# A change to a kernel

A Trainium2 kernel in raw Bass. Each change is traced through the code before it is run; then its result is given, and at the end why.

## The inputs

From the reference program:

~~~python
kernel_name = 'mk_flamingo_gated_d2_seqx_r8_30edf2'
~~~

The reference program's inputs, by name, type and shape:

~~~text
x: float32 [8, 256, 256]
ctx_1024: float32 [8, 64, 128]
g_xattn: float32 [2]
g_ffn: float32 [2]
L0_xattn_Wq: float32 [256, 2048]
L0_xattn_Wk: float32 [128, 2048]
L0_xattn_Wv: float32 [128, 2048]
L0_xattn_Wo: float32 [2048, 256]
L0_xattn_gq: float32 [128]
L0_xattn_gk: float32 [128]
L0_ffn_router_weight: float32 [64, 256]
L0_ffn_e_bias: float32 [64]
L0_ffn_w_gate: float32 [64, 256, 88]
L0_ffn_w_up: float32 [64, 256, 88]
L0_ffn_w_down: float32 [64, 88, 256]
L0_ffn_sh_gate: float32 [256, 88]
L0_ffn_sh_up: float32 [256, 88]
L0_ffn_sh_down: float32 [88, 256]
L1_xattn_Wq: float32 [256, 256]
L1_xattn_bq: float32 [256]
L1_xattn_Wk: float32 [128, 256]
L1_xattn_bk: float32 [256]
L1_xattn_Wv: float32 [128, 256]
L1_xattn_bv: float32 [256]
L1_xattn_Wkv_dca: float32 [128, 512]
L1_xattn_bkv_dca: float32 [512]
L1_xattn_qn_w: float32 [16]
L1_xattn_qn_b: float32 [16]
L1_xattn_kn_w: float32 [16]
L1_xattn_kn_b: float32 [16]
L1_xattn_kn_dca_w: float32 [16]
L1_xattn_kn_dca_b: float32 [16]
L1_xattn_Wo: float32 [256, 256]
L1_xattn_bo: float32 [256]
L1_ffn_gate_weight: float32 [8, 256]
L1_ffn_gate_up_weights: float32 [8, 352, 256]
L1_ffn_down_weights: float32 [8, 256, 176]
L1_ffn_shared_gate_up: float32 [704, 256]
L1_ffn_shared_down: float32 [256, 352]
~~~

## The kernel

This version passes the check below. Parts that the changes do not touch are left out, as marked.

~~~python
from contextlib import ExitStack
import concourse.bass as bass
from concourse import mybir
F32 = mybir.dt.float32
F32R = mybir.dt.float32r
I32 = mybir.dt.int32
ACT = mybir.ActivationFunctionType
ALU = mybir.AluOpType
AX = mybir.AxisListType
P = 128
B, SQ, DIM = 8, 256, 256
SKV, CDIM = 64, 128
T = B * SQ
NT = T // P
G = 4
NG = NT // G
C = DIM // P
# ... lines 18 to 28 left out
EPS0 = 1e-5
# ... lines 30 to 35 left out
class RingEnd:
    def __init__(self, ring):
        self.ring, self.base, self.even, self.k = ring, 0, 0, 0
    def at(self, before, each=0, i=0):
        assert each % 2 == 0
        self.base, self.even, self.k = before + each * i, before % 2, 0
# ... lines 42 to 54 left out
    def evacuated(self, eng, back=1):
        eng.wait_ge(self.ring.free, self.base + self.k - back + 1)
    def skip(self, n):
        self.k += n
class Chain:
    def __init__(self, eng, sem):
        self.eng, self.sem, self.base, self.k = eng, sem, 0, 0
    def at(self, base):
        self.base, self.k = base, 0
# ... lines 64 to 67 left out
    def wait(self, k=None):
        self.eng.wait_ge(self.sem, self.base + (self.k if k is None else k))
def flamingo(nc, a, out, stages=4):
    with ExitStack() as ctx:
# ... lines 72 to 105 left out
        before = sb("before", [P, 8, 8])
# ... lines 107 to 290 left out
        Q_PREP, Q_STEP = 4, 20
        S_PREP, S_STEP = 8, 16
        T_PREP, T_STEP = 8, 16
        T_HEADS = 8
        Q2, S2, T2 = Q_STEP * NG, S_PREP + S_STEP * NG, T_STEP * NG
        QR, SR, TR, TRF = 2, 2, 4, 3
        Q3, S3, T3 = Q2 + QR * NG, S2 + SR * NG, T2 + TR * NG + 3
# ... lines 298 to 306 left out
        def _(sp):
# ... lines 308 to 334 left out
            for e in done1.values():
# ... lines 336 to 362 left out
            def next_context(i):
                sp.wait_ge(t_ring.full, T4 + 1 if i is first_group else T4 + TF + TA * (i - 1) + 1)
                sp.dma_start(ctx_rows[:], ctx_d[(i + 1) * P:(i + 2) * P, :] if i is first_group else
                             ctx_d[bass.ds((i + 1) * P, P), :]).then_inc(ctx_loaded, 16)
            first_group = 0
# ... lines 368 to 384 left out
        def _(pool):
# ... lines 386 to 415 left out
            def scatter(i, q):
                pool.wait_ge(y_ready, 4 * i + q + 1)
                for e in range(2):
                    if not (i is first_step and q == 0):
# ... lines 420 to 451 left out
            first_group = 0
            def key_blocks(i):
                pool.wait_ge(t_ring.free, T4 + TA * i + (2 if i is first_group else 4))
# ... lines 455 to 464 left out
        def _(dve):
            qr = q_ring.end()
# ... lines 467 to 492 left out
            def row_stats(i):
                dve.sem_inc(wait_done, 1)
                for j in range(G):
                    ch.add(dve.bn_stats(stats[:, j, :], x[:, G * i + j, :]))
                ch.wait()
                dve.sem_inc(wait_done, 1)
                for j in range(G):
                    ch.add(dve.bn_aggr(mv[:, j, :], stats[:, j, :]))
                ch.wait()
# ... lines 502 to 505 left out
            def row_apply(i):
                for j in range(G):
                    dve.tensor_scalar(xn[:, j, :], x[:, G * i + j, :], mv[:, j, 0:1], rstd[:, j:j + 1],
                                      ALU.subtract, ALU.mult).then_inc(xn_ready, 1)
            def normed(i, eps):
                row_stats(i)
                row_roots(eps)
                row_apply(i)
            NORMED_CHAIN = 2 * G + 1 + ROOT_CHAIN
            def keys_in():
                for g in range(4):
                    dve.tensor_copy(ksb[:, 4 * g:4 * g + 4, :], qr.read(dve)[:].rearrange(
                        "p (h d) -> p h d", h=4)).then_inc(q_ring.free, 1)
            def key_squares(par):
                ksq = raw[:, par, 0:2, :].rearrange("p j (h d) -> p (j h) d", d=D0)
                qr.evacuated(dve)
# ... lines 522 to 526 left out
            def key_scale():
                ch.add(dve.tensor_scalar(kstat[:, 0, :], kstat[:, 0, :], 1.0 / D0, EPS0, ALU.mult, ALU.add))
# ... lines 529 to 533 left out
            def residual(m, j, i=None, gate=0, one_bank=False):
                dve.wait_ge(o_full, G * m + j + 1)
                i = m if i is None else i
# ... lines 537 to 543 left out
            def softmax_pieces(i, par):
# ... lines 545 to 553 left out
                def shift(j):
                    dve.tensor_tensor(tile(j), tile(j), over(small[:, j, 0, 0:H0]), ALU.subtract).then_inc(shifted, 1)
                def sums(j):
                    dve.wait_ge(exp_done, G * i + j + 1)
                    dve.sem_inc(wait_done, 1)
                    ch.add(dve.tensor_reduce(small[:, j, 1, 0:H0], tile(j), AX.X, ALU.add))
                    ch.wait()
                    ch.add(dve.reciprocal(small[:, j, 1, 0:H0], small[:, j, 1, 0:H0]))
                    ch.wait()
                def divide(j, before):
                    if before is not None:
                        dve.wait_ge(t_ring.full, before)
                    dve.tensor_tensor(prob.rearrange("p (h k) -> p h k", h=H0), tile(j),
                                      over(small[:, j, 1, 0:H0]), ALU.mult).then_inc(attn_ready, 1)
                return by_norm, maximum, shift, sums, divide
            dve.wait_ge(x_loaded, 16)
            normed(0, EPS0)
            keys_in()
            dve.wait_ge(gqk_loaded, 32)
            dve.scalar_tensor_tensor(out=gscale[:], in0=gqk[:, 0:1], scalar=float(D0) ** -0.5,
                                     in1=gqk[:, 1:2], op0=ALU.mult, op1=ALU.mult).then_inc(gqk_ready, 1)
            key_squares(1)
            key_scale()
            assert ch.k == PREP_CHAIN
            def split_tokens(i):
                dve.wait_ge(xnT_rounded, i + 1)
                dve.tensor_tensor(xnT_rest[:], xnT[:], xnT_top[:], ALU.subtract).then_inc(xnT_ready, 1)
            split_tokens(0)
            for g in range(4):
                dve.wait_ge(wq_rounded, g + 1)
                w = slice(512 * g, 512 * (g + 1))
                dve.tensor_tensor(wq_lo[:, :, w], wq[:, :, w], wq_hi[:, :, w], ALU.subtract).then_inc(wq_split, 1)
            def step(i, first_, last):
                qr.at(Q_PREP, Q_STEP, i)
                ch.at(PREP_CHAIN + STEP_CHAIN * i - (0 if first_ else SOFT_CHAIN))
                by_norm, maximum, shift, sums, divide = softmax_pieces(i - 1, (i + 1) % 2)
                t0 = T_PREP + T_STEP * i - T_HEADS + (0 if last else 2)
                def out(j):
                    residual(i - 1, j, one_bank=True)
                pieces = {0: (by_norm, 0, maximum, 0), 1: (shift, 0, by_norm, 1), 2: (maximum, 1, shift, 1),
                          3: (sums, 0), 4: (divide, 0), 5: (sums, 1), 6: (divide, 1, by_norm, 2),
                          7: (maximum, 2, shift, 2, out, 0), 8: (by_norm, 3, maximum, 3), 9: (sums, 2),
                          10: (divide, 2, out, 1), 11: (shift, 3), 13: (sums, 3), 14: (divide, 3, out, 2)}
                if not first_:
                    dve.wait_ge(s_ring.free, S_PREP + S_STEP * (i - 1) + 8)
                for h in range(H0):
                    dve.tensor_copy(qT[:, h % 3, :], qr.read(dve)[:]).then_inc(q_ring.free, 1)
                    if not first_:
                        run = pieces.get(h, ())
                        for piece, j in zip(run[0::2], run[1::2]):
                            if piece is divide:
# ... lines 605 to 622 stand in the diff
                if not last:
                    key_scale()
# ... lines 625 to 630 stand in the diff
            step(0, True, False)
# ... lines 632 to 638 stand in the diff
                for half in range(2):
                    dve.wait_ge(s_ring.free, S2 + SR * i + half + 1)
                    h = slice(half * 2 * P, (half + 1) * 2 * P)
                    at = sh_h[:, i, h]
                    dve.tensor_tensor(at, sh_g[:, h], qr.read(dve)[0:I0, 0:2 * P],
                                      ALU.mult).then_inc(q_ring.free, 1)
            dve.wait_ge(s_ring.free, S_PREP + S_STEP * (NG - 1) + 8)
            by_norm, maximum, shift, sums, divide = softmax_pieces(NG - 1, (NG - 1) % 2)
            T_LAST = T2 - T_HEADS + TRF
            for j in range(G):
                by_norm(j)
                maximum(j)
                shift(j)
                if j:
                    sums(j - 1)
# ... lines 654 to 661 stand in the diff
            def tiles(v, n=E0):
                return v.rearrange("p (j e) -> p j e", j=G)
            def group_max(dst, v):
                return dve.tensor_reduce(dst, v.rearrange("p (g e) -> p g e", e=8), AX.X, ALU.max)
            def wide(v, n=8):
                return v.unsqueeze(2).to_broadcast([P, v.shape[1], n])
            def by8(v):
                return v.rearrange("p (g e) -> p g e", e=8)
            def rank_below(dst, v, count, t0, t1):
                a0 = v.unsqueeze(2).to_broadcast([P, G, 8, 8])
                a1 = v.unsqueeze(3).to_broadcast([P, G, 8, 8])
                r0, r1 = (t.rearrange("p (j g k) -> p j g k", j=G, g=8) for t in (t0, t1))
                ch.add(dve.tensor_tensor(r0, a0, a1, ALU.is_gt))
                ch.add(dve.tensor_tensor(r1, a0, a1, ALU.is_ge))
                ch.wait()
                ch.add(dve.tensor_tensor(r1, r1, before[:].unsqueeze(1).to_broadcast([P, G, 8, 8]), ALU.mult))
                ch.wait()
                ch.add(dve.tensor_tensor(t0, t0, t1, ALU.max))
                ch.wait()
                ch.add(dve.tensor_reduce(t1[:, 0:8 * G], by8(t0), AX.X, ALU.add))
                ch.wait()
                ch.add(dve.tensor_scalar(dst, t1[:, 0:8 * G], count - 0.5, None, ALU.is_lt))
                ch.wait()
            dve.wait_ge(r_const, 3)
            dve.wait_ge(r_loaded, 64)
            dve.wait_ge(zeroed, 16 * (NA + 1))
            ROUTE_CHAIN = NORMED_CHAIN + 22 + 2 * G
            ROUTE_BASE = PREP_CHAIN + STEP_CHAIN * NG - KEY_CHAIN
            def route(i, last):
                ch.at(ROUTE_BASE + ROUTE_CHAIN * i)
# ... lines 692 to 699 stand in the diff
                m = part[10]
                m1, cnt, m2, dup, gs, gm = (m[:, 32 * n:32 * n + 32] for n in range(6))
                top, sums = part[11][:, 0:32], part[11][:, 32:32 + G]
                ch.add(dve.tensor_tensor(tiles(sc), tiles(sig), e_bias[:].unsqueeze(1).to_broadcast([P, G, E0]),
                                         ALU.add))
                ch.wait()
                ch.add(group_max(m1, sc))
                ch.wait()
                ch.add(dve.tensor_tensor(by8(eq), by8(sc), wide(m1), ALU.is_equal))
                ch.wait()
                ch.add(dve.tensor_reduce(cnt, by8(eq), AX.X, ALU.add))
                ch.add(dve.scalar_tensor_tensor(out=oth, in0=eq, scalar=-FAR, in1=sc, op0=ALU.mult, op1=ALU.add))
                ch.wait()
                ch.add(group_max(m2, oth))
                ch.add(dve.tensor_scalar(dup, cnt, 1.5, 1.0, ALU.is_ge, ALU.subtract))
                ch.wait()
                ch.add(dve.scalar_tensor_tensor(out=dup, in0=dup, scalar=FAR, in1=m1, op0=ALU.mult, op1=ALU.add))
                ch.wait()
                ch.add(dve.tensor_tensor(m2, m2, dup, ALU.max))
                ch.wait()
                ch.add(dve.tensor_tensor(gs, m1, m2, ALU.add))
                ch.wait()
                rank_below(gm, gs.rearrange("p (j g) -> p j g", j=G), 4, t0, t1)
                ch.add(dve.tensor_tensor(by8(msk), by8(sc), wide(gm), ALU.mult))
                ch.wait()
                dve.sem_inc(wait_done, 1)
                for j in range(G):
                    ch.add(dve.max(top[:, 8 * j:8 * j + 8], tiles(msk)[:, j, :]))
                ch.wait()
                dve.sem_inc(wait_done, 1)
                for j in range(G):
                    ch.add(dve.match_replace(tiles(rep)[:, j, :], top[:, 8 * j:8 * j + 8], tiles(msk)[:, j, :],
                                             -FAR))
                ch.wait()
                ch.add(dve.tensor_tensor(sel, rep, msk, ALU.not_equal))
                ch.wait()
                ch.add(dve.tensor_tensor(t0, sel, sig, ALU.mult))
                ch.wait()
                ch.add(dve.tensor_reduce(sums, tiles(t0), AX.X, ALU.add))
                if i is not first_group:
                    dve.wait_ge(t_ring.free, T2 + TRF + TR * i)
                dve.tensor_tensor(keys2[:, :, i // (NG // 2), :], tiles(sel), key_base[:, G * i:G * (i + 1)].unsqueeze(
                    2).to_broadcast([P, G, E0]), ALU.mult).then_inc(key_ready, 1)
                ch.wait()
                if i > 1:
                    dve.wait_ge(table_stored[i % 2], 16 * (i // 2))
                ch.add(dve.tensor_scalar(sums, sums, 1e-20, None, ALU.add))
                ch.wait()
                ch.add(dve.reciprocal(sums, sums))
                ch.wait()
                dve.scalar_tensor_tensor(out=xw[:, i % 2, :, DIM:ROW], in0=tiles(t0), scalar=2.5,
                                         in1=sums.unsqueeze(2).to_broadcast([P, G, E0]), op0=ALU.mult,
                                         op1=ALU.mult).then_inc(rows_ready, 1)
                if i is first_group:
                    residual(NG - 1, G - 1, one_bank=True)
                    dve.wait_ge(o_read, 2 + NT)
                assert last or ch.k == ROUTE_CHAIN
            ch.at(ROUTE_BASE)
            ch.add(dve.memset(keys2, 0.0))
            ch.wait()
            ROUTE_BASE += 1
            first_group = 0
            route(first_group, False)
            for i in range(1, NG - 1):
                route(i, False)
            route(NG - 1, True)
            sl = Chain(dve, slot_chain)
            dve.wait_ge(t_ring.free, T2 + TR * NG)
            def largest(dst, src):
                for r in range(CAP // 8):
                    sl.add(dve.max(dst[:, 8 * r:8 * r + 8], src))
                    sl.wait()
                    if r < CAP // 8 - 1:
                        sl.add(dve.match_replace(src, dst[:, 8 * r:8 * r + 8], src, 0.0))
                        sl.wait()
            largest(cand[:], keyT[:])
            dve.drain().then_inc(slots_ready, 1)
            lr = t_ring.end()
            lr.at(T2 + TR * NG)
            dve.tensor_copy(lists[:], lr.read(dve)[:, 0:2 * E0]).then_inc(t_ring.free, 1)
            lr.evacuated(dve)
            dve.tensor_scalar(taken[:], lists[:, 0:E0], 0.0, None, ALU.is_gt).then_inc(list_step, 1)
            dve.tensor_scalar(keep[:], lr.read(dve)[:, 0:E0], spare[:, 0:1], float(CAP), ALU.add,
                              ALU.is_lt).then_inc(t_ring.free, 1)
            lr.evacuated(dve)
            dve.tensor_tensor(late[:], lists[:, E0:2 * E0], keep[:], ALU.mult).then_inc(list_step, 1)
            dve.tensor_copy(slotsT[:], lr.read(dve)[:, 0:E0]).then_inc(t_ring.free, 1)
            dve.wait_ge(t_ring.free, T3)
            sl.add(dve.tensor_scalar(part[0][:, 0:E0], slotsT[:], -1.0, float(K0 * T), ALU.mult, ALU.add))
            sl.add(dve.tensor_scalar(part[1][:, 0:E0], slotsT[:], 0.0, None, ALU.is_equal))
            sl.wait()
            sl.add(dve.tensor_copy(src_idx[:], part[0][:, 0:E0]))
            sl.add(dve.tensor_tensor(part[1][:, 0:E0], part[1][:, 0:E0], spare[:], ALU.mult))
            sl.wait()
            sl.add(dve.tensor_scalar(src_idx[:], src_idx[:], 3, None, ALU.logical_shift_right))
            sl.wait()
            sl.add(dve.tensor_tensor(dst_idx[:], src_idx[:], part[1][:, 0:E0], ALU.add))
# ... lines 797 to 801 left out
            def experts(i, last):
                qr.at(Q3, 4, i)
                for q in range(4):
# ... lines 805 to 807 left out
                    b = qr.read(dve)
                    dve.tensor_tensor(act_h[:, q % 2, :], act_g[:, q % 2, :], b[0:I0, 0:2 * P],
                                      ALU.mult).then_inc(q_ring.free, 1)
                    if i is not first_step:
# ... lines 812 to 836 left out
            def project_keys(par):
                b = qr.read(dve)[:].rearrange("p (s h d) -> p s h d", s=2, h=H1)
                bias = bkv1[:].rearrange("p (s h d) -> p s h d", s=2, h=H1)
                def values(o, bt, v_):
                    rows = slice(o * SKV, (o + 1) * SKV)
                    return dve.tensor_tensor(
                        v_blocks[rows, par, bt, :, o, :], v_[rows].rearrange("p (q o) d -> p q o d", o=2)[:, :, o, :],
                        bias[rows, 1].rearrange("p (q o) d -> p q o d", o=2)[:, :, o, :], ALU.add)
                for o in range(2):
                    values(o, o, b[:, 1])
                dve.tensor_tensor(qk1[:, G * H1:QK, :], b[:, 0], bias[:, 0], ALU.add).then_inc(q_ring.free, 1)
                b = qr.read(dve)[:, 0:DIM].rearrange("p (h d) -> p h d", h=H1)
                values(0, 1, b)
                values(1, 0, b).then_inc(q_ring.free, 1)
            def project_queries():
                for half in range(2):
                    dve.tensor_tensor(
                        qk1[:, 2 * half * H1:2 * (half + 1) * H1, :].rearrange("p (j h) d -> p j (h d)", j=2),
                        qr.read(dve)[:].rearrange("p (j n) -> p j n", j=2),
# ... lines 856 to 911 left out
            def attention(i, norm, last):
                ch.at(ATT_BASE + FRONT_CHAIN + NORMED_CHAIN + ATT_CHAIN * i)
                qr.at(Q4 + QA, QA, i)
# ... lines 915 to 940 left out
                if not last:
                    row_stats(norm)
                    row_roots(EPS0)
# ... lines 944 to 946 left out
                if not last:
                    row_apply(norm)
# ... lines 949 to 958 left out
            qr.at(Q4)
# ... lines 960 to 984 left out
            normed(0, EPS0)
            add_up(1)
            dve.wait_ge(acc_used, 2 * NA)
            row_stats(1)
            add_up(2)
            project_queries()
            row_roots(EPS0)
            deviation(2, 0, G * H1)
            scale_queries()
            row_apply(1)
# ... lines 995 to 1034 left out
            def products(i, j, before=None):
                for p in range(5):
                    if before is not None and p in (2, 4):
                        split_products(i, before, (0, 1) if p == 2 else (2, 3))
                    dve.wait_ge(s_ring.free, S5 + SM * i + 5 * j + p + 1)
                    b = qr.read(dve)
# ... lines 1041 to 1048 left out
            def mixture(i, last):
                ch.at(MIX_BASE + MIX_CHAIN * i)
                qr.at(Q5, QM, i)
                tr.at(T5 + TMF, TM, i)
                products(i, 0)
                if i is first_mixture:
                    split_down()
                if not last:
                    row_stats(i + 1)
                products(i, 1, 0)
                if not last:
                    row_roots(EPS0)
                residual(3 * NG + i, 0, i, 3)
                if not last:
                    row_apply(i + 1)
# ... lines 1064 to 1087 left out
        def _(act):
            sr, tr, qr = s_ring.end(), t_ring.end(), q_ring.end()
# ... lines 1090 to 1106 left out
            def values_in(p0, p1):
                for p in range(p0, p1):
                    b = sr.read(act)
                    lo = vw[0:SKV, :, p, :]
                    act.activation(lo, b[0:SKV, :].rearrange("p (b n) -> p b n", b=2), ACT.Copy)
                    act.activation(vw[SKV:P, 0, p, :], b[SKV:P, DIM:2 * DIM], ACT.Copy)
                    act.activation(vw[SKV:P, 1, p, :], b[SKV:P, 0:DIM], ACT.Copy).then_inc(s_ring.free, 1)
            def exponential(i, j, par):
                act.wait_ge(shifted, G * i + j + 1)
                v = raw[:, par, j, :]
                act.activation(v, v, ACT.Exp).then_inc(exp_done, 1)
            def attn_out(j):
                for g in range(2):
                    act.activation(attnT[:, j % 2, 4 * g:4 * g + 4, :], tr.read(act)[:].rearrange(
                        "p (h t) -> p h t", h=4), ACT.Copy).then_inc(t_ring.free, 1)
            def tokens_in():
                for c in range(C):
                    b = tr.read(act)
                    act.activation(xnT_top[:, c, :], b[:], ACT.Copy)
                    act.activation(xnT[:, c, :], b[:], ACT.Copy).then_inc(t_ring.free, 1)
                act.drain().then_inc(xnT_rounded, 1)
            def fold_in(half):
                for p in range(4 * half, 4 * half + 4):
                    act.activation(wvo[:, 2 * p:2 * p + 2, :], sr.read(act)[:].rearrange("p (o n) -> p o n", o=2),
                                   ACT.Copy).then_inc(s_ring.free, 1)
            context_in(0)
            tokens_in()
            act.wait_ge(gates_loaded, 32)
            act.activation(gates[:], gates[:], ACT.Tanh).then_inc(gates_ready, 1)
            fold_in(0)
            act.wait_ge(wq_loaded, 16)
            for g in range(4):
                w = slice(512 * g, 512 * (g + 1))
                act.activation(wq_hi[:, :, w], wq[:, :, w], ACT.Copy).then_inc(wq_rounded, 1)
            act.wait_ge(gqk_ready, 1)
            keys_in()
            fold_in(1)
            def step(i, first_, last):
                qr.at(Q_PREP, Q_STEP, i)
                sr.at(S_PREP - (0 if first_ else 4), S_STEP, i)
                tr.at(T_PREP - (0 if first_ else T_HEADS), T_STEP, i)
                def scores_out(pair):
                    b = sr.read(act)
                    act.activation(raw[:, i % 2, :, 2 * pair * SKV:2 * (pair + 1) * SKV],
                                   b[:].rearrange("p (j n) -> p j n", j=G), ACT.Copy).then_inc(s_ring.free, 1)
                exps, outs = {2: 0, 3: 1, 8: 2, 12: 3}, {5: 0, 8: 1, 12: 2, 15: 3}
                for h in range(H0):
                    qr.skip(1)
                    qr.evacuated(act)
                    act.activation(q2_hi[:, h % 3, :], qT[:, h % 3, :], ACT.Square)
                    if not (first_ and h < 2):
                        act.wait_ge(q2_split, H0 * i + h - 1)
                    act.activation(q2[h % 2], qT[:, h % 3, :], ACT.Square).then_inc(q2_ready, 1)
                    if not first_ and h < 2:
                        values_in(4 + 2 * h, 6 + 2 * h)
                    if not last and h == 4:
                        context_in((i + 1) % 2)
                    if not first_ and h in outs:
                        attn_out(outs[h])
                    if not first_ and h in exps:
                        exponential(i - 1, exps[h], (i + 1) % 2)
                    if h >= 3 and h % 2:
                        scores_out((h - 3) // 2)
# ... lines 1170 to 1206 stand in the diff
                    route_front(i + 1)
                rows = slice(half * E0, (half + 1) * E0)
                act.activation(keyT[rows, bass.ds(G * P * (i - half * (NG // 2)), G * P)], tr.read(act)[rows, :],
                               ACT.Copy).then_inc(t_ring.free, 1)
            for i in range(NG):
                route(i, i // (NG // 2), i == NG - 1)
            def transposed(q):
                act.activation(xgT[:, q % 2], tr.read(act)[:].rearrange(
                    "p (e c t) -> p e c t", e=2, c=C), ACT.Copy).then_inc(t_ring.free, 1)
            def experts(i, last):
                tr.at(T3 + 1, 4, i)
                sr.at(S3, 4, i)
                for q in range(4):
                    act.activation(act_g[:, q % 2, :], sr.read(act)[0:I0, 0:2 * P],
                                   ACT.Silu).then_inc(s_ring.free, 1)
                    if not (last and q == 3):
                        transposed(q + 1)
            tr.at(T3)
            transposed(0)
            with act.Fori(0, NQ - 1) as i:
                experts(i, False)
            experts(NQ - 1, True)
            def front(i, alone=False):
                b = tr.read(act)
                for kind, (lo, hi) in enumerate(((0, MAIN), (MAIN, SKV))):
                    dst = ctx1T[:, kind, :].rearrange("p (b k) -> p b k", b=3)
                    src = b[:, 0:P].rearrange("p (b k) -> p b k", b=2)
                    act.activation(dst[:, 0:2, lo:hi], src[:, :, lo:hi], ACT.Copy)
                    ins = act.activation(dst[:, 2, lo:hi], src[:, 0, lo:hi], ACT.Copy)
                ins.then_inc(t_ring.free, 1)
                if not alone:
                    tokens1_in()
            def tokens1_in():
                for c in range(C):
                    act.activation(xnT[:, c, :], tr.read(act)[:], ACT.Copy).then_inc(t_ring.free, 1)
            def squares(i, lo=0, hi=QK):
                act.wait_ge(q_ring.free, Q4 + QA * i + (QA if lo == 0 else 2))
                act.activation(qk1_sq[:, lo:hi, :], qk1[:, lo:hi, :], ACT.Square).then_inc(q1_squared, 1)
            def keys1_in():
                src = tr.read(act)[:, 0:C * P].rearrange("p (n k) -> p n k", k=SKV)
                dst = k1T[:].rearrange("p c (b k) -> p (c b) k", b=2)
                for n, (lo, hi) in enumerate(((0, MAIN), (MAIN, SKV))):
                    ins = act.activation(dst[:, :, lo:hi], src[:, :, lo:hi], ACT.Identity,
                                         scale=norm_cols[:, 2 + 2 * n:3 + 2 * n], bias=norm_cols[:, 3 + 2 * n:4 + 2 * n])
                ins.then_inc(t_ring.free, 1)
            def queries1_in():
                for c in range(C):
                    act.activation(q1T[:, c, :], tr.read(act)[:], ACT.Identity, scale=norm_cols[:, 0:1],
                                   bias=norm_cols[:, 1:2]).then_inc(t_ring.free, 1)
            def scores_in(i):
                for j in range(G):
                    for c in range(C):
                        act.activation(soft[:, j, c * 512:(c + 1) * 512], sr.read(act)[:], ACT.Copy,
# ... lines 1260 to 1272 left out
            def attention(i, last):
                sr.at(S4 + SA, SA, i)
                tr.at(T4 + TF, TA, i)
                def exponential(j):
                    act.wait_ge(shifted, NT + 2 * (G * i + j) + 2)
                    act.activation(soft[:, j, :], soft[:, j, :], ACT.Exp).then_inc(exp_done, 1)
                def attn_out(j):
                    for g in range(2):
                        act.activation(attnT[:, j % 2, 4 * g:4 * g + 4, :], tr.read(act)[:].rearrange(
                            "p (h t) -> p h t", h=4), ACT.Copy).then_inc(t_ring.free, 1)
# ... lines 1283 to 1288 left out
                exponential(0)
                exponential(1)
# ... lines 1291 to 1295 left out
                attn_out(0)
                exponential(2)
                if last:
                    round_weights(0)
                exponential(3)
                if last:
                    round_weights(1)
                attn_out(1)
# ... lines 1304 to 1308 left out
                attn_out(2)
                context_out(1)
                attn_out(3)
# ... lines 1312 to 1324 left out
            sr.at(S4)
# ... lines 1326 to 1336 left out
            def mixture(i, last):
                sr.at(S5, SM, i)
                tr.at(T5 + TMF, TM, i)
                def silu(j, before=None):
                    for p in range(5):
                        if before is not None and p in (2, 4):
                            act_out(before, (0, 1) if p == 2 else (2, 3))
                        b = sr.read(act)
# ... lines 1345 to 1360 left out
                if i is first_mixture:
# ... lines 1362 to 1377 left out
        def _(pe):
            qr, sr, tr = q_ring.end(), s_ring.end(), t_ring.end()
# ... lines 1380 to 1383 left out
            def keys():
                for g in range(4):
                    pe.matmul(qr.fill(pe)[:], ctxK[:], wk[:, 512 * g:512 * (g + 1)],
# ... lines 1387 to 1394 left out
            def fold(half):
# ... lines 1396 to 1398 left out
                for p in range(4 * half, 4 * half + 4):
                    b = sr.fill(pe)
# ... lines 1401 to 1404 left out
            def values(par, p0, p1):
                for p in range(p0, p1):
                    b = sr.fill(pe)
                    for o in range(2):
                        mm = pe.matmul(b[:, o * DIM:(o + 1) * DIM], ctxV[:, par, o * SKV:o * SKV + P],
                                       wvo[:, 2 * p + o, :], start=True, stop=True)
                    mm.then_inc(s_ring.full, 1)
            def transpose_xn(m, settled=True):
                pe.wait_ge(xn_ready, G * (m + 1))
                for c in range(C):
                    b = tr.fill(pe)
                    for j in range(G):
                        mm = pe.transpose(b[:, j * P:(j + 1) * P], xn[:, j, c * P:(c + 1) * P], ident[:])
                    mm.then_inc(t_ring.full, 1)
                if settled:
                    tr.evacuated(pe)
            pe.wait_ge(const_ready, 2)
            context_in(0)
            tr.evacuated(pe)
# ... lines 1424 to 1437 left out
            def output(i, j, later=0):
                tr.evacuated(pe, 1 + later)
                pe.wait_ge(o_read, G * i + j + 2)
                for p in range(8):
                    mm = pe.matmul(o_banks[0][:, 0:DIM], attnT[:, j % 2, p, :], vw[:, j // 2, p, :],
                                   start=(p == 0), stop=(p == 7))
                mm.then_inc(o_full, 1)
            def step(i, first_, last):
                qr.at(Q_PREP, Q_STEP, i)
                sr.at(S_PREP - (0 if first_ else 4), S_STEP, i)
                tr.at(T_PREP - (0 if first_ else T_HEADS), T_STEP, i)
                pe.wait_ge(xnT_ready, i + 1)
                s_bank = [None]
                def scores(h, done):
                    qr.evacuated(pe, done - h)
                    pe.wait_ge(q2_split, H0 * i + h + 1)
                    place = [(h ^ 1) if j >= 2 else h for j in range(G)]
                    for half in range(2):
                        at, row = slice(half * 2 * P, (half + 1) * 2 * P), place[2 * half]
                        for n, v in enumerate((q2_hi, q2_lo)):
                            mm = pe.matmul(n_bank[0:H0, at], band_r[:, H0 - 1 - row:2 * H0 - 1 - row],
                                           v[:, h % 3, at], start=(h == half == n == 0),
                                           stop=(h == H0 - 1 and half == n == 1))
                    if h == H0 - 1:
                        mm.then_inc(q_norm, 1)
                    if h % 2 == 0:
                        s_bank[0] = sr.fill(pe)
                    for j in range(G):
                        at = (2 * j + place[j] % 2) * SKV
                        mm = pe.matmul(s_bank[0][:, at:at + SKV], qT[:, h % 3, j * P:(j + 1) * P],
                                       kT[:, h, (j // 2) * SKV:(j // 2 + 1) * SKV], start=True, stop=True)
                    if h % 2:
                        mm.then_inc(s_ring.full, 1)
                turns, outs = {5: 0, 8: 1, 12: 2, 15: 3}, {6: 0, 9: 1, 13: 2}
                for h in range(H0):
                    b = qr.fill(pe)
                    if first_ and h % 4 == 0:
                        pe.wait_ge(wq_split, h // 4 + 1)
                    terms = [(w, v, c) for c in range(C) for w, v in (
                        (wq_hi, xnT_top), (wq_hi, xnT_rest), (wq_lo, xnT_top))]
                    for n, (w, v, c) in enumerate(terms):
                        mm = pe.matmul(b[:], w[:, c, h * D0:(h + 1) * D0], v[:, c, :],
                                       start=(n == 0), stop=(n == len(terms) - 1))
                    mm.then_inc(q_ring.full, 1)
                    if not first_ and h < 2:
                        values((i - 1) % 2, 4 + 2 * h, 6 + 2 * h)
                    if not last and h == 4:
                        context_in(i + 1)
                    if not first_ and h in turns:
                        transpose_attn(i - 1, turns[h])
                    if not first_ and h in outs:
                        output(i - 1, outs[h])
                    if h >= 2:
                        scores(h - 2, h + 1)
                scores(H0 - 2, H0)
                scores(H0 - 1, H0)
# ... lines 1494 to 1524 stand in the diff
                        for c in range(C):
                            mm = pe.matmul(b[0:I0, 0:2 * P], sh_gu[:, c, o:o + I0],
# ... lines 1527 to 1539 stand in the diff
                    route_front(i + 1)
                pe.wait_ge(key_ready, i + 1)
                b = tr.fill(pe)
                pe.sem_inc(pe_wait_done, 1)
                for j in range(G):
                    mm = pe.transpose(b[:, j * P:(j + 1) * P], keys2[:, j].rearrange("p h e -> p (h e)"), ident[:])
                mm.then_inc(t_ring.full, 1)
            first_group = 0
            route(first_group, False)
            with pe.Fori(1, NG - 1) as i:
                route(i, False)
            route(NG - 1, True)
            tr.at(T2 + TR * NG)
            pe.wait_ge(slots_ready, 1)
            pe.transpose(tr.fill(pe)[:, 0:P], cand[:], ident[:]).then_inc(t_ring.full, 1)
            pe.wait_ge(list_step, 1)
            pe.matmul(tr.fill(pe)[:, 0:E0], ones[:], taken[:], start=True, stop=True).then_inc(t_ring.full, 1)
            pe.wait_ge(list_step, 2)
            pe.wait_ge(reversal_ready, 2)
            b = tr.fill(pe)[:, 0:E0]
            pe.matmul(b, ident[:], lists[:, 0:E0], start=True, stop=False)
            pe.matmul(b, reversal[:], late[:], start=False, stop=True).then_inc(t_ring.full, 1)
            def transpose_rows(i, q):
                pe.wait_ge(xg_loaded[q], 32 * (i + 1))
                b = tr.fill(pe)
                for e in range(2):
                    for c in range(C):
                        at = (2 * e + c) * P
                        mm = pe.transpose(b[:, at:at + P], xg[:, q, e, c * P:(c + 1) * P], ident[:])
                mm.then_inc(t_ring.full, 1)
            def experts(i, last):
                qr.at(Q3, 4, i)
                sr.at(S3, 4, i)
                tr.at(T3 + 1, 4, i)
                for q in range(4):
                    pe.wait_ge(w_loaded[q], 32 * (i + 1))
                    tr.evacuated(pe)
                    for ring, end, o in ((s_ring, sr, 0), (q_ring, qr, I0)):
                        b = end.fill(pe)
                        for e in range(2):
                            for c in range(C):
                                mm = pe.matmul(b[0:I0, e * P:(e + 1) * P], w_gu[:, q, e, c, o:o + I0],
                                               xgT[:, q % 2, e, c, :], start=(c == 0), stop=(c == C - 1))
                        mm.then_inc(ring.full, 1)
                    if not (last and q == 3):
                        transpose_rows(i + (q + 1) // 4, (q + 1) % 4)
                    qr.evacuated(pe)
                    if q < 2:
                        pe.wait_ge(y_ready if i is not first_step else o_read,
                                   4 * i + q - 1 if i is not first_step else 2 + NT)
                    else:
# ... lines 1591 to 1602 left out
            first_group = 0
            def front(i):
                pe.wait_ge(ctx_loaded, 16 * (NG + i + 1))
                pe.transpose(tr.fill(pe)[:, 0:P], ctx_rows[:], ident[:]).then_inc(t_ring.full, 1)
                if i is not first_group:
                    transpose_xn(2 * NG + i)
                else:
                    tr.evacuated(pe)
                    projections(i)
            def projections(i):
                if i is not first_group:
                    tr.evacuated(pe, 5)
                for swapped in range(2):
                    b = qr.fill(pe)[:, 0:DIM] if swapped else qr.fill(pe)[:]
# ... lines 1617 to 1621 left out
            def project_queries():
                for half in range(2):
                    b = qr.fill(pe)
# ... lines 1625 to 1647 left out
            def scores1(i):
                pe.wait_ge(t_ring.free, T4 + TF + TA * i)
                pe.wait_ge(k_blocks_ready, 4 * (i + 1))
                for j in range(G):
                    for c in range(C):
                        pe.matmul(sr.fill(pe)[:], q1T[:, c, j * P:(j + 1) * P],
# ... lines 1654 to 1665 left out
            def attention(i, last):
                qr.at(Q4 + QA, QA, i)
                sr.at(S4 + SA, SA, i)
# ... lines 1669 to 1684 left out
                def contexts(j):
                    tr.evacuated(pe, tr.k - place["a", j] + 1)
# ... lines 1687 to 1693 left out
                def output(j):
                    pe.wait_ge(c1_ready, G * i + j + 1)
                    b = o_banks[j % 2][:, DIM:2 * DIM]
                    for c in range(C):
                        pe.matmul(b, c1T[:, j % 2, c, :], wo1[:, c, :], start=(c == 0), stop=False)
                    pe.matmul(b, ones[0:1, 0:P], bo1[:], start=False, stop=True).then_inc(o_full, 1)
# ... lines 1700 to 1707 left out
                output(0)
                transpose_attn(3)
                output(1)
# ... lines 1711 to 1715 left out
                output(2)
                output(3)
# ... lines 1718 to 1720 left out
            qr.at(Q4)
            sr.at(S4)
# ... lines 1723 to 1742 left out
            def mixture(i, last):
                qr.at(Q5, QM, i)
                sr.at(S5, SM, i)
                tr.at(T5 + TMF, TM, i)
                def gates_ups(j, before=None):
                    for p in range(5):
                        if before is not None and p in (2, 4):
                            turn(before, (0, 1) if p == 2 else (2, 3))
                        for o, (ring, end) in enumerate(((s_ring, sr), (q_ring, qr))):
# ... lines 1752 to 1769 left out
                def down(j):
                    pe.wait_ge(o_read, G * (3 * NG + i) + j + 1)
                    for f in range(FC):
                        n = min(P, W1 - f * P)
                        if f % 4 == 0:
                            tr.evacuated(pe, tr.k - turned[j] + 4 - f // 4)
# ... lines 1776 to 1782 left out
                if i is first_mixture:
# ... lines 1784 to 1788 left out
                if not last:
                    tr.evacuated(pe)
# ... lines 1791 to 1835 left out
~~~

## The check

Each version is built for the chip and then run in the instruction-level simulator with its race detector on. The run must end, and the outputs must be finite and agree with the reference within bounds. A version can fail by a data race, a semaphore race, a deadlock, NaN or inf, wrong values, a read of memory that it has not written, or a refusal by the build. The simulator fills memory that was never written with NaN and refuses most reads of bytes that still belong to an earlier tile. The race detector takes semaphore waits and drains, with what follows from them, as order. Queue order serves between TensorE's matmuls and transposes, except in the row-tile case below; on another engine it does not order a compute instruction's write after an earlier compute instruction's read, whatever the distance. It also counts as data races, when nothing orders them, two engines on one PSUM bank and 32-partition quadrant, reads included; two matmuls from different row tiles of one tiling mode into one bank and quadrant; and two Pool instructions in which different Q7 cores both read or both write the same 16 partitions, the cores being counted from each operand's start partition. A wait on an engine's compute instruction covers its earlier compute instructions. Most reads of SBUF or PSUM bytes last written under another tensor's name are refused, padding included.

## Change 1, to the kernel above

~~~diff
--- before.py
+++ after.py
@@ -605,18 +605,17 @@
                                 divide(j, t0 + 2 * j if j else None)
                             else:
                                 piece(j)
-                    if h == 12 and not last:
-                        row_stats(i + 1)
-                    if h == 15 and not last:
+                    if h == 12:
+                        row_stats(0 if last else i + 1)
+                    if h == 15:
                         row_roots(EPS0)
-                if not last:
-                    row_apply(i + 1)
+                row_apply(0 if last else i + 1)
                 dve.wait_ge(q_norm, 2 * i + 1)
                 dve.tensor_copy(n_rows[:], n_bank[0:H0, :]).then_inc(n_copied, 1)
                 if not last:
                     keys_in()
                     key_squares((i + 1) % 2)
-                if not first_:
+                if not (first_ or last):
                     out(3)
                 dve.wait_ge(q_norm, 2 * i + 2)
                 ch.add(dve.tensor_scalar(qvar[:], n_bank[:, 0:G * H0], 1.0 / D0, EPS0, ALU.mult, ALU.add))
@@ -625,6 +624,8 @@
                     split_tokens(i + 1)
                 ch.wait()
                 inverse_root(rq[:], qvar[:], G * H0)
+                if last:
+                    out(3)
                 assert first_ or last or ch.k == STEP_CHAIN, (ch.k, STEP_CHAIN)
             dve.wait_ge(gates_ready, 1)
             dve.wait_ge(x_rest_loaded, 16)
@@ -632,7 +633,6 @@
             with dve.Fori(1, NG - 1) as i:
                 step(i, False, False)
             step(NG - 1, False, True)
-            normed(0, EPS0)
             first_group = 0
             def shared_product(i):
                 qr.at(Q2, QR, i)
@@ -654,8 +654,6 @@
                     divide(j - 1, T_LAST + 2 * (j - 1) if j > 1 else None)
                 if j > 1:
                     residual(NG - 1, j - 2, one_bank=True)
-                if j == 2:
-                    shared_product(0)
             sums(G - 1)
             divide(G - 1, T_LAST + 2 * (G - 1))
             dve.drain().then_inc(done1["dve"], 1)
@@ -692,8 +690,7 @@
                 dve.wait_ge(t_ring.free, T2 - T_HEADS + TRF if i is first_group else T2 + TRF + TR * i - 1)
                 if not last:
                     normed(i + 1, EPS0)
-                if i is not first_group:
-                    shared_product(i)
+                shared_product(i)
                 if i is first_group:
                     residual(NG - 1, G - 2, one_bank=True)
                 sig, sc, eq, oth, msk, rep, t0, t1, sel = [sigs[:, i % 2, :]] + part[1:8] + part[0:1]
@@ -1170,37 +1167,47 @@
                 scores_out(H0 // 2 - 1)
                 if not last:
                     tokens_in()
-                values_in(0, 8 if last else 4)
-                if not last:
+                if not last:
+                    values_in(0, 4)
                     keys_in()
             step(0, True, False)
             with act.Fori(1, NG - 1) as i:
                 step(i, False, False)
             step(NG - 1, False, True)
-            def route_front(i):
-                sr.at(S2, SR, i)
+            def rows_in(i):
                 for c in range(C):
                     act.activation(xnT[:, c, :], tr.read(act)[:], ACT.Copy).then_inc(t_ring.free, 1)
                 if i > 1:
                     act.wait_ge(table_stored[i % 2], 16 * (i // 2))
                 act.activation(xw[:, i % 2, :, 0:DIM], xn[:], ACT.Copy)
+            def sigmoids(i):
                 act.activation(sigs[:, i % 2, :], tr.read(act)[:, 0:G * E0], ACT.Sigmoid).then_inc(t_ring.free, 1)
+            def silus(i):
+                sr.at(S2, SR, i)
                 if i is not first_group:
                     act.wait_ge(q_ring.free, Q2 + QR * i)
                 for half in range(2):
                     act.activation(sh_g[:, half * 2 * P:(half + 1) * 2 * P], sr.read(act)[0:I0, 0:2 * P],
                                    ACT.Silu).then_inc(s_ring.free, 1)
+            def route_front(i):
+                rows_in(i)
+                sigmoids(i)
+                silus(i)
             first_group = 0
-            exponential(NG - 1, 0, (NG - 1) % 2)
             tr.at(T2 - T_HEADS)
-            route_front(first_group)
-            for j in range(G):
-                if j + 1 < G:
-                    exponential(NG - 1, j + 1, (NG - 1) % 2)
+            rows_in(first_group)
+            for j in range(3):
+                exponential(NG - 1, j, (NG - 1) % 2)
+                values_in(3 * j, min(3 * j + 3, 8))
+            sigmoids(first_group)
+            attn_out(0)
+            exponential(NG - 1, G - 1, (NG - 1) % 2)
+            for j in range(1, G):
                 attn_out(j)
             act.drain().then_inc(done1["act"], 1)
             for e in done1.values():
                 act.wait_ge(e, 1)
+            silus(first_group)
             def route(i, half, last):
                 tr.at(T2 + TRF, TR, i)
                 if not last:
@@ -1494,31 +1501,31 @@
                 if not last:
                     keys()
                     transpose_xn(i + 1, False)
-                if not first_:
-                    output(i - 1, G - 1, 0 if last else C)
+                if not (first_ or last):
+                    output(i - 1, G - 1, C)
                 pe.wait_ge(n_copied, i + 1)
                 pe.sem_inc(pe_wait_done, 1)
                 for j in range(G):
                     mm = pe.transpose(n_bank[:, j * H0:(j + 1) * H0], n_rows[:, j * P:(j + 1) * P],
                                       ident[0:H0, 0:H0])
                 mm.then_inc(q_norm, 1)
-                values(i % 2, 0, 8 if last else 4)
-                if not last:
+                if not last:
+                    values(i % 2, 0, 4)
                     transpose_keys(i + 1)
             step(0, True, False)
             for i in range(1, NG - 1):
                 step(i, False, False)
             step(NG - 1, False, True)
-            def route_front(i):
-                qr.at(Q2, QR, i)
-                sr.at(S2, SR, i)
-                transpose_xn(NG + i)
+            def logits_out():
                 b = tr.fill(pe)
                 for j in range(G):
                     for c in range(C):
                         mm = pe.matmul(b[:, j * E0:(j + 1) * E0], xnT[:, c, j * P:(j + 1) * P], rwT[:, c, :],
                                        start=(c == 0), stop=(c == C - 1))
                 mm.then_inc(t_ring.full, 1)
+            def shared_gates(i):
+                qr.at(Q2, QR, i)
+                sr.at(S2, SR, i)
                 for half in range(2):
                     for ring, end, o in ((s_ring, sr, 0), (q_ring, qr, I0)):
                         b = end.fill(pe)
@@ -1527,13 +1534,22 @@
                                            xnT[:, c, half * 2 * P:(half + 1) * 2 * P], start=(c == 0),
                                            stop=(c == C - 1))
                         mm.then_inc(ring.full, 1)
+            def route_front(i):
+                transpose_xn(NG + i)
+                logits_out()
+                shared_gates(i)
             pe.wait_ge(r_loaded, 64)
             tr.at(T2 - T_HEADS)
-            route_front(0)
+            transpose_xn(NG, False)
+            output(NG - 2, G - 1, C)
+            tr.evacuated(pe)
+            logits_out()
+            values((NG - 1) % 2, 0, 8)
             for j in range(G):
                 transpose_attn(NG - 1, j)
                 output(NG - 1, j)
             pe.drain().then_inc(done1["pe"], 1)
+            shared_gates(0)
             def route(i, last):
                 tr.at(T2 + TRF, TR, i)
                 if not last:
~~~

### Trace

1. Hunks in order.
 - DVE `step`: the last step now runs `row_stats(0)`, `row_roots`, `row_apply(0)` (x, stats, mv, xn, chain, `xn_ready`). `out(3)` of the last step moves behind `inverse_root` (`o_full`, x, o_banks[0]).
 - DVE: `normed(0, EPS0)` after the steps is removed.
 - DVE tail: `shared_product(0)` leaves the j == 2 trip.
 - DVE `route`: `shared_product(i)` runs for every i, the first included, before `residual(NG - 1, G - 2)`.
 - ACT: the last step loses `values_in(0, 8)`. `route_front` splits into `rows_in`, `sigmoids`, `silus`. The tail interleaves exponentials with `values_in`, and `silus(first_group)` stands after the `done1` waits (xnT, xw, vw, sigs, sh_g, t_ring, s_ring).
 - PE: the last step loses `output(2, 3)` and `values(1, 0, 8)`. The tail does `transpose_xn`, that output, logits, values, four attention turns and a drain, and then `shared_gates(0)`.

2. Constants: T = 2048, NT = 16, NG = 4, G = 4, C = 2. Q2 = 80, S2 = 8 + 64 = 72, T2 = 64, T_HEADS = 8, TRF = 3, T_LAST = 59.

3. Does the chain count still meet `ROUTE_BASE`? The old last step had no normed part and no key part, and `normed(0)` followed it. The new one has the normed part inside: 2G from `row_stats`, 1 + ROOT_CHAIN from `row_roots`. The total is still PREP + 4·STEP − KEY after the last softmax. It closes.

4. `xn_ready`: `normed(0)` gives 4, steps 0 to 2 bring 16, and the last `row_apply(0)` brings 20. `transpose_xn(NG, False)` waits for `G * (m + 1)` = 20. The previous reader of xn is `transpose_xn(3, False)` in PE step 2. ACT's `tokens_in` reads its result and raises `xnT_rounded`, on which `split_tokens(3)` waits, so the overwrite in step 3 is ordered. x of group 0 was finished by residuals (0, j) in step 1. `output(1, 0)` waits for `o_read` 6, and the DVE then waits on its `o_full`, so `row_stats(0)` reads settled bytes.

5. Moved `output(NG - 2, G - 1, C)`: `tr.evacuated(pe, 3)` with base 56 and k = 2 waits for 56 + 2 − 3 + 1 = 56. That is the end of the last step's eight attention reads (base 48). DVE's `out(3)` waits for `o_full` 12. PE reaches this output after the second `q_norm` increment, and the DVE has already done `row_apply(0)` and `n_copied` by then. No cycle here.

6. S ring: the last step starts at 52 and uses 4 + 8 = 12, reaching 64. The DVE wait `S_PREP + S_STEP * (NG - 1) + 8` is also 64, so it does not need the moved values. Values 0 to 7 bring 72 = S2. The ACT slices (0,3), (3,6), (6,8) cover eight. vw is rewritten only after a values matmul that PE issues behind `output(2, 3)`, so that read is ordered.

7. Attention tail, run by hand.
 - ACT does `rows_in` (t 57, 58), exp 0, values 0–2, exp 1, values 3–5, exp 2, values 6–7, sigmoid (t 59), attn_out 0, exp 3, attn_out 1 to 3.
 - DVE j = 1 gives shift 1, sums 0, divide 0. At j = 2, shift 2 comes before `divide(1, 61)`, so exp 2 and the sigmoid can run.
 - That frees 59, PE fills 60 and 61, and the DVE continues. `residual(3, 0)` gets `o_full` 13.
 - At j = 3, shift 3 precedes sums 2, `divide(2, 63)` and `residual(3, 1)`. Then sums 3 and `divide(3, 65)` follow, and the DVE drains into `done1["dve"]`.
 No cycle up to this point. Residuals (3, 2) and (3, 3) have not been issued yet.

8. What does PE need for its drain? The loop's last trip calls `output(3, 3)`, with `pe.wait_ge(o_read, G * i + j + 2)` = 12 + 3 + 2 = 17. Where does `o_read` stand? Its increments lie in left-out lines, but its count is fixed by other printed waits. `output(0, 0)` asks for 2 before any residual, and after `residual(NG - 1, G - 1)` the DVE asks for `2 + NT` = 18 with sixteen residuals behind it. So 17 means fifteen residuals, up to and including (3, 2). This also fits the purpose: all these outputs use `o_banks[0][:, 0:DIM]`, and `output(3, 3)` must not overwrite what `residual(3, 2)` still reads.

9. When does the DVE issue `residual(3, 2)`? In `route(first_group, False)` the order is now: wait `t_ring.free` 59, `normed(1)`, `shared_product(i)`, and only then `if i is first_group: residual(NG - 1, G - 2, one_bank=True)`. The old text guarded the product with `if i is not first_group:`, so the residual came without waiting for it.

10. What does `shared_product(0)` wait for? `dve.wait_ge(s_ring.free, S2 + SR * i + half + 1)` = 73 in its first half. Values bring the ring to 72. The 73rd increment comes from ACT's `silus(first_group)`, whose `sr.read` needs s_ring.full 73 from PE's `shared_gates(0)`.
 - PE issues `shared_gates(0)` after `pe.drain().then_inc(done1["pe"], 1)`, hence after `output(3, 3)`.
 - ACT issues `silus(first_group)` after `for e in done1.values(): act.wait_ge(e, 1)`, which includes `done1["pe"]`.

11. The circle is therefore: DVE waits at `shared_product(0)` for s_ring.free 73; ACT waits for `done1["pe"]`; PE waits in `output(3, 3)` for `o_read` 17; and that needs `residual(3, 2)`, which stands behind the DVE's wait. Can anything break it? Could the DVE reach the residual by another path? No: its queue is in order (the Trainium skill's VectorE queue is strict FIFO), and `residual(NG - 1, G - 2, one_bank=True)` appears only there. Could another increment raise `s_ring.free` to 73? Every s_ring item through 72 is accounted for in step 6, and item 73 is filled only by `shared_gates(0)`. PE's wait sits in front of that fill in its own instruction stream. The circle holds.

12. Remaining places. `shared_gates(0)` reads xnT before PE issues the transposes of group 1, and ACT's `rows_in(1)` follows those through t_ring.full, so xnT is safe. `normed(1)` overwrites xn after free 59, which follows the xw copy on ACT. Aliases of xw and sigs are in left-out lines; nothing printed shows a clash. attnT is rewritten only after outputs that PE issued earlier, and divide 0 rewrites prob after `out(3)`.

13. Weighing: no earlier race or wrong count was found. The circle of step 11 depends on no timing, since each of the three engines stands at a wait that only another of them can satisfy. The forecast is a hang at the first routing group, with `residual(3, 2)` never issued.

Verdict before the run: it deadlocks (chance of passing: 3 in 100).

### Result

The version deadlocked.

~~~text
DeadlockException: Deadlock detected!
simulate(): machine quiescent with 37 timeline(s) still parked — deadlock:
  Core 0: PE waits for DVE, DVE waits for ACT, ACT waits for PE.
  The program has branches, so an instruction said to be still to come may never run.
  Core 0: PE is stuck at I-7189 (Matmult, kernel.py:1449): o_read (Sem138) is 16 and must be >= 17. DVE I-1609 (TensorScalarPtr, kernel.py:538) would add 1, but comes 4 instructions after I-1603, where DVE is stuck; 33 more instructions would add to it.
  Core 0: DVE is stuck at I-1603 (EventSemaphore, just before kernel.py:643): s
~~~

## Trying a fix

Step 11 found it: PE stands in output(3, 3) with o_read 16 and not 17; DVE I-1603 is the wait in shared_product(0), ahead of residual(3, 2) at I-1609. The semaphore text is cut. That residual has to precede the product; nothing before it needs done1["pe"].

~~~diff
--- before.py
+++ after.py
@@ -691,7 +691,7 @@
                 if not last:
                     normed(i + 1, EPS0)
-                shared_product(i)
                 if i is first_group:
                     residual(NG - 1, G - 2, one_bank=True)
+                shared_product(i)
                 sig, sc, eq, oth, msk, rep, t0, t1, sel = [sigs[:, i % 2, :]] + part[1:8] + part[0:1]
                 m = part[10]
~~~

residual(3, 2) needs only o_full 15, which PE reaches at o_read 16. It raises o_read to 17, so output(3, 3), the drain, shared_gates(0) and silus(0) follow, and s_ring.free reaches 73 and 74. No chain or ring count moves. The risk left is a race that the hang hid: rows_in and sigmoids now precede the values, and the places of xw and sigs are not printed. That weighs moderately. Chance of passing: 77 in 100.

The patched version passed the check.

The run confirms the one swap, with no second fault behind it; the patched version was not run on a chip. The patch cures the circle and gives up no part of the change: the first product merely follows a residual that has to come before it, and later trips keep their order. The forecast's "rows_in and sigmoids now precede the values" is false for the second: `sigmoids(first_group)` follows all three `values_in` slices.

## Why change 1 failed

Each stream issues in order, so a wait may count only on increments that do not themselves depend on work queued behind it. The rule comes from the code.

Before the change, `route_front(0)` on PE and `route_front(first_group)` on ACT filled and released the shared items ahead of the attention turns of group 3, so the product at `j == 2` could be met.

A chip would hang too: the Trainium skill's page on debugging hangs lists unsatisfiable semaphore waits as a cause.

The trace in hindsight. The forecast was right, and steps 8 to 11 decided it. Step 8 rested on left-out lines for the increments of `o_read` and inferred the count from `2 + NT` = 18 after sixteen residuals. The message confirms it: 16 is 2 plus fourteen residuals, through (3, 1). The passing run bears out, for the checker, the findings of steps 3 to 7, since the patched version keeps the chain count, the moved `output(NG - 2, G - 1, C)` and the ACT tail. Step 12 left the aliases of `xw` and `sigs` open, as they lie in left-out lines; the passing run raised nothing there.

To carry over. When a producer is moved behind an all-engine `done` barrier, check that its consumer does not stand ahead of work another engine needs to reach that barrier; here the last-but-one residual had to precede the shared product.
